# A change to a kernel

A Trainium2 kernel in Tile. Each change is traced through the code before it is run; then its result is given, and at the end why.

## The inputs

From the reference program:

~~~python
kernel_name = 'mk_seq_postln_d4_jaxref_r8_78e143'
~~~

The reference program's inputs, by name, type and shape:

~~~text
L0_attn_x: float32 [1, 1024, 256]
L0_attn_Wq: float32 [256, 2048]
L0_attn_Wk: float32 [256, 512]
L0_attn_Wv: float32 [256, 512]
L0_attn_Wo: float32 [2048, 256]
L0_attn_lam: float32 [16]
L0_ffn_Wr: float32 [256, 8]
L0_ffn_Wg: float32 [8, 256, 256]
L0_ffn_Wu: float32 [8, 256, 256]
L0_ffn_Wd: float32 [8, 256, 256]
L1_attn_Wq: float32 [256, 2048]
L1_attn_bq: float32 [2048]
L1_attn_Wk: float32 [256, 2048]
L1_attn_bk: float32 [2048]
L1_attn_Wv: float32 [256, 2048]
L1_attn_bv: float32 [2048]
L1_attn_Wo: float32 [2048, 256]
L1_attn_bo: float32 [256]
L1_ffn_w_gate_up: float32 [2048, 256]
L1_ffn_w_proj: float32 [256, 1024]
L2_attn_W_qkv: float32 [768, 256]
L2_attn_W_proj: float32 [256, 256]
L2_ffn_gate_W_packed: int32 [2048, 128]
L2_ffn_gate_scales: float32 [2048, 8]
L2_ffn_up_W_packed: int32 [2048, 128]
L2_ffn_up_scales: float32 [2048, 8]
L2_ffn_down_W_packed: int32 [256, 1024]
L2_ffn_down_scales: float32 [256, 64]
L3_attn_Wq: float32 [2048, 256]
L3_attn_Wk: float32 [512, 256]
L3_attn_Wv: float32 [512, 256]
L3_attn_Wo: float32 [256, 2048]
L3_attn_q_scale: float32 [128]
L3_attn_k_scale: float32 [128]
L3_ffn_router_w: float32 [64, 256]
L3_ffn_gate_up_proj: float32 [64, 128, 256]
L3_ffn_down_proj: float32 [64, 256, 64]
L3_ffn_shared_gate_w: float32 [64, 256]
L3_ffn_shared_up_w: float32 [64, 256]
L3_ffn_shared_down_w: float32 [256, 64]
L3_ffn_shared_expert_gate_w: float32 [1, 256]
~~~

## The kernel

This version passes the check below. Parts that the changes do not touch are left out, as marked.

~~~python
import math
from itertools import chain
from contextlib import ExitStack, contextmanager
import ml_dtypes
import numpy as np
import concourse.bass as bass
import concourse.tile as tile
from concourse import mybir
from concourse._compat import with_exitstack
from concourse.bass_types import dram_disjoint_views
from concourse.masks import make_causal_mask, make_identity
F32 = mybir.dt.float32
# ... lines 13 to 19 left out
P = 128
T = 1024
NT = T // P
D = 256
NC = D // P
HALF = 512
PAD = 64
NEG = -1e30
LN_EPS = 1e-5
E3 = 64
K3 = 8
REGION = T
ROW = D + 2 * K3 + E3
ALWAYS, MOST = 12, 60
class Kit:
    def __init__(self, ctx, tc):
        self.tc, self.nc = tc, tc.nc
        self.count = 0
        sizes = {
            "const": 1, "state": 1, "w": 10, "st": 16,
        }
        self.pools = {
            n: ctx.enter_context(tc.tile_pool(name=n, bufs=b)) for n, b in sizes.items()
        }
        self.later = []
        self.scattering = False
        self.pools["dram"] = ctx.enter_context(
            tc.tile_pool(name="dram", bufs=1, space=bass.MemoryType.DRAM)
        )
        self.constants()
    @contextmanager
    def scope(self, wide=2, **sizes):
        with ExitStack() as ctx:
            for n, b in sizes.items():
                self.pools[n] = ctx.enter_context(
                    self.tc.tile_pool(name=f"{n}_{self.count}", bufs=b, reuse_waits="tile")
# ... lines 56 to 66 left out
    def tile(self, pool, shape, dtype=F32, tag=None, bufs=None):
        self.count += 1
        tag = tag or pool
        return self.pools[pool].tile(
            list(shape), dtype, tag=tag, name=f"{tag}_{self.count}", bufs=bufs
        )
    def wide(self):
        return self.tile("wide", [P, 2 * HALF])
    def bank(self):
        return self.tile("bank", [P, HALF])
    def weights(self, shape, source):
        t = self.tile("w", shape)
        self.nc.sync.dma_start(out=t, in_=source)
        return t
# ... lines 81 to 114 left out
        self.xT = self.tile("state", [P, NC, PAD + T], tag="xT")
# ... lines 116 to 124 left out
    def in_order(self, transfers=False):
        e = mybir.EngineType
        engines = {e.PE, e.Activation, e.DVE, e.Pool}
        return self.tc.manual_schedule(engines=engines | {e.SP} if transfers else engines)
    def xcols(self, c, lo, n):
        return self.xT[:, c, PAD + lo : PAD + lo + n]
    def project(self, out, weight, lo, n):
        for c in range(NC):
            self.nc.tensor.matmul(
                out, lhsT=weight(c), rhs=self.xcols(c, lo, n), start=c == 0, stop=c == NC - 1
            )
    def project_rows(self, out, weight, lo, n=P):
# ... lines 137 to 141 left out
        ps = self.bank()
# ... lines 143 to 149 left out
        ps = ps.rearrange("p (c n) -> p c n", c=NC)
# ... lines 151 to 158 left out
        for half in range(2):
            self.norm_half(half)
    def norm_half(self, half):
        tiles = range(4 * half, 4 * half + 4)
# ... lines 163 to 208 left out
        probs = self.tile("p4", [P, 2 * HALF])
# ... lines 210 to 219 left out
        for lo in range(0, n, HALF):
# ... lines 221 to 232 left out
    def ffn(self, chunks, count, hidden, before=iter(()), lag=LAG):
        nc = self.nc
        acc = [self.wide() for _ in range(NC)]
        held = {}
        def add_up(i, half):
            size, gate, up, down, more = held[i] if half == 0 else held.pop(i)
# ... lines 239 to 261 left out
    def add_ffn(self, acc, half, scale=None):
        nc = self.nc
        yT = [self.tile("p4", [P, HALF]) for _ in range(NC)]
# ... lines 265 to 281 left out
class Pair:
    def __init__(self, k, blocks, on_pe=False):
        self.k, self.blocks, self.on_pe = k, blocks, on_pe
        self.width = 32 * sum(blocks)
        n = min(n for n in k.pt_bufs if n >= sum(blocks))
        self.pt = k.tile("pt", [P, 4, n * 32], tag=f"pt{n}", bufs=k.pt_bufs[n])
    def columns(self, slot):
        lo = 32 * self.blocks[0] if slot else 0
        return slice(lo, lo + 32 * self.blocks[slot])
    def turn(self, probs, slot):
        k, n = self.k, self.blocks[slot] * P
        if slot == 0:
            self.turned = k.tile("turned", [P, k.turned])[:, : 4 * self.width]
        squares = self.turned.rearrange("p (b r) -> p b r", b=4)[:, :, self.columns(slot)]
        k.nc.vector.transpose(
            squares.rearrange("p b (k q) -> p b k q", q=32),
            probs[:, :n].rearrange("p (k i b) -> p b k i", b=4, i=32),
        )
        if slot == 1:
            for a in range(4):
                k.nc.sync.dma_start(
                    out=self.pt[:, a, : self.width],
                    in_=self.turned[a * 32 : a * 32 + 32, :].rearrange("i (b r) -> i b r", b=4),
                )
# ... lines 306 to 308 left out
        for lo in range(0, blocks, 4):
# ... lines 310 to 319 left out
    def values(self, out, value, b, last):
        first = b >= self.blocks[0]
        lo = 32 * self.blocks[0] if first else 0
        rhs = self.pt[:, :, lo + b * 32 : lo + b * 32 + 32]
        if not first:
            rhs = self.pt[:, :, : 64 * self.blocks[0]].rearrange("p a (s r) -> p s a r", s=2)
            rhs = rhs[:, :, :, b * 32 : b * 32 + 32]
        out = out[:, P:] if first else out
        self.k.nc.tensor.matmul(
            out.rearrange("p (a q) -> p a q", q=32) if first
            else out.rearrange("p (s a q) -> p s a q", s=2, q=32),
            lhsT=value, rhs=rhs, start=b == 0, stop=last,
# ... lines 332 to 334 left out
class Pipe:
    lag = 5
    depth = 1
    def __init__(self, k, base, slope, more):
        self.k, self.base, self.slope, self.more = k, base, slope, more
        self.pairs = 0
        self.soon = []
        self.turning = []
        self.first, self.rest, self.queued, self.left = [], [], [], 0.0
# ... lines 344 to 366 stand in the diff
            if pair.on_pe:
                self.turning.append(pair.turn_on_pe(probs, slot))
            else:
                pair.turn(probs, slot)
        for waiting in self.soon, self.queued:
            for q in waiting:
                q[0] -= 1
            while waiting and waiting[0][0] <= 0:
                self.rest.append(waiting.pop(0)[1])
    def turn_on(self):
        measure = next(self.turning[0], None)
        if measure is None:
            self.turning.pop(0)
        return measure or 0.0
    def step(self):
        while self.rest:
            measure = next(self.rest[0], None)
            if measure is not None:
                return measure
            self.rest.pop(0)
    def reach(self, pairs):
        while self.pairs < pairs:
            self.left -= self.step()
    def fill(self, beat=None):
# ... lines 391 to 398 stand in the diff
                self.left -= measure
                since += measure
            if beat and since > BEAT:
                since = 0.0
# ... lines 403 to 412 stand in the diff
    nc = k.nc
    k.near, k.near_first = (k.tile("mask", [P, 2, P], BF16, tag=n) for n in ("near", "near_first"))
    mask = k.tile("mask", [P, P])
    for h in range(2):
        rows = slice(h * 64, h * 64 + 64)
        nc.gpsimd.memset(mask, 0.0)
        for first in range(2):
            sides = ((h * 64 - 1, 1, -1), (PAD - h * 64, -1, 1))
            for base, step, mult in ((-PAD, 1, 0),) if first else sides:
# ... lines 422 to 425 left out
            for b in range(2):
                if first == 0:
                    nc.gpsimd.tensor_copy(k.near[rows, b], mask[rows])
                if first == 0 or b == 0:
                    nc.gpsimd.tensor_copy(k.near_first[rows, b], mask[rows])
    k.same = k.tile("mask", [P, P], BF16, tag="same")
# ... lines 432 to 437 left out
def attn0(k, a):
# ... lines 439 to 464 left out
    def rotated(weight, half, first, second, scale):
        parts = []
# ... lines 467 to 486 left out
    def operands(g, half):
# ... lines 488 to 493 left out
        if heads:
            cols = slice(PAD + half * HALF, PAD + (half + 1) * HALF)
            own = [slice(j * 64, j * 64 + 64) for j in range(2)]
# ... lines 497 to 520 left out
    k.moe_rows = k.tile("dram", [T, D], tag="moe_rows")
# ... lines 522 to 538 left out
        ps = k.bank()[:, :16].rearrange("p (t e) -> p t e", t=2)
# ... lines 540 to 559 left out
        ps = k.bank()
# ... lines 561 to 572 left out
        for _ in operands(*runs[0]):
            pass
        units = [(g, t) for g in range(4) for t in range(NT)]
# ... lines 576 to 648 left out
    by = total.rearrange("p (r f b) -> p r f b", r=2, f=2)
    factor, sums, norm = (st[:, 2 + i, :4].rearrange("p (r b) -> p r b", r=2) for i in range(3))
# ... lines 651 to 667 left out
    norm = st[:, 4, :4]
# ... lines 669 to 679 left out
    for at in range(4):
# ... lines 681 to 715 left out
    gu = k.tile("gu", [P, 8, NC, 512])
    wd = k.tile("wd", [P, 8, NC, D])
    rows = k.moe_rows
    results = k.tile("dram", [blocks * P, D], tag="moe_results")
# ... lines 720 to 729 left out
        return k.tile("route", shape, dtype)
    before, all_ones = (k.tile("route", [P, P], BF16, tag=n, bufs=1) for n in ("before", "ones"))
# ... lines 732 to 736 left out
    count = k.tile("route", [P, P], I32, tag="count", bufs=1)
    nc.gpsimd.iota(count, pattern=[[1, P]], base=0, channel_multiplier=0)
    cols = k.tile("route", [P, P], tag="cols", bufs=1)
    nc.gpsimd.tensor_copy(cols, count)
    part = k.tile("route", [P, 1], I32, tag="part", bufs=1)
    nc.gpsimd.iota(part, pattern=[[1, 1]], base=0, channel_multiplier=1)
    place = k.tile("route", [P, 1], tag="place", bufs=1)
    nc.gpsimd.tensor_copy(place, part)
    mine = k.tile("route", [P, 2, NT, 8], tag="mine", bufs=1)
# ... lines 746 to 765 left out
    sums = [small([P, 16]) for _ in range(4)]
# ... lines 767 to 769 left out
    for i, by in enumerate((1, 2, 4)):
# ... lines 771 to 774 left out
    at = k.tile("route", [P, NT, 8], tag="at", bufs=1)
# ... lines 776 to 782 left out
    slot = small([P, 2 * NT])
    nc.vector.tensor_reduce(slot, mine.rearrange("p k t e -> p (k t) e"), axis=AX.X, op=ALU.add)
    slots = k.tile("const", [P, 2 * NT], I32, tag="slots")
    nc.vector.tensor_copy(slots, slot)
    column, block = small([P, 2 * NT], I32), small([P, 2 * NT], I32)
    nc.vector.tensor_scalar(column, slots, 127, None, ALU.bitwise_and)
    nc.vector.tensor_scalar(block, slots, 7, None, ALU.logical_shift_right)
    is_column = k.tile("route", [P, 2 * NT, P], BF16, tag="is_column", bufs=1)
    is_block = k.tile("route", [P, 2, NT, 2, blocks], BF16, tag="is_block", bufs=1)
    hit = k.tile("route", [P, 2, NT, blocks], tag="hit", bufs=1)
# ... lines 793 to 803 left out
    ps = k.bank()[:, : 2 * blocks].rearrange("p (i b) -> p i b", i=2)
# ... lines 805 to 814 left out
    passed = k.tile("route", [P, blocks, 7], tag="passed", bufs=1)
# ... lines 816 to 821 left out
    experts = k.tile("route", [P, blocks], I32, tag="experts", bufs=1)
# ... lines 823 to 825 left out
    tokens = k.tile("route", [P, blocks], I32, tag="tokens", bufs=1)
# ... lines 827 to 838 left out
        ps = k.bank()[:, :D]
# ... lines 840 to 843 left out
        xTs[b] = k.tile("xT", [P, NC, P])
        nc.vector.tensor_copy(xTs[b], two_transposes(taken_rows.pop(b)))
    def hidden(b):
        e = nc.tensor.value_load(experts[0:1, b : b + 1], min_val=0, max_val=7)
        ps, x = k.bank(), xTs.pop(b)
        for c in range(NC):
            nc.tensor.matmul(
                ps, lhsT=x[:, c, :], rhs=gu[:, bass.ds(e, 1), c, :],
                start=c == 0, stop=c == NC - 1,
            )
        s, h = k.tile("s", [P, D]), k.tile("h", [P, D])
        nc.scalar.activation(s, ps[:, :D], AF.Silu)
        nc.vector.scalar_tensor_tensor(h, s, 7.0, ps[:, D:], ALU.min, ALU.mult)
        hs[b] = e, h
    def turned_hidden(b):
        e, h = hs.pop(b)
        hTs[b] = e, k.tile("hT", [P, NC, P])
# ... lines 861 to 863 left out
        ps = k.bank()[:, :D]
# ... lines 865 to 889 left out
def attn1(k, a):
# ... lines 891 to 918 left out
    for _ in load(0):
# ... lines 920 to 925 left out
        ps = k.bank()[:, :256]
        k.project(ps, lambda c: wq[j // 4][:, c, (j % 4) * P : (j % 4 + 1) * P], g * 256, 256)
        out = queries[g].rearrange("p h (t j) -> p h t j", j=16)[:, :, :, j]
        ps = ps.rearrange("p (h t) -> p h t", h=4)
        nc.scalar.activation(out, ps, AF.Identity, bias=scaled_bq[:, j : j + 1], scale=scale)
# ... lines 931 to 933 left out
        ps, at = k.bank(), 4 * g + h
# ... lines 935 to 941 left out
        ps = k.bank()
# ... lines 943 to 961 left out
        while piece not in done:
# ... lines 963 to 977 left out
    units = [(g, h, half, s) for g in range(4) for h in range(4) for half in range(2) for s in range(4)]
# ... lines 979 to 992 left out
        count = 4 * half + 2 * pair + 2
# ... lines 994 to 1002 left out
        at = 4 * g + h
# ... lines 1004 to 1011 left out
    results, slots, prob = k.moe
# ... lines 1013 to 1024 left out
        at = t % 4
# ... lines 1026 to 1030 left out
    beside, now = ffn2_weights(k, a), [0, 0]
    pipe = Pipe(k, 1.85, 0.36, more)
    with k.in_order(transfers=True):
        for t in range(NT):
            two = k.tile("ot", [P, 2, D])
# ... lines 1036 to 1038 left out
        for t, count in ((0, 0), (2, 3), (4, 4), (6, 5)):
# ... lines 1040 to 1046 left out
        for count, (g, h, half, s) in enumerate(units):
# ... lines 1048 to 1071 left out
        for _ in pipe.drain():
            pass
        for _ in beside:
# ... lines 1075 to 1088 left out
    ps = k.bank()
    nc.tensor.matmul(ps, lhsT=k.blocks, rhs=size, start=True, stop=True)
# ... lines 1091 to 1099 left out
def ffn1_weights(k, a):
    k.ternary = []
    for j in range(2):
        for n in ("gate", "up", "down"):
            k.ternary.append(k.tile("dram", [P, 2, HALF], BF16, tag=f"ternary_{n}{j}"))
            for i in range(2):
                out = k.ternary[-1][:, i, :]
                if n == "down":
                    at = (4 * j + 2 * i) * P
                    rows = a["L1_ffn_w_proj"][at : at + 2 * P, :]
                    rows = rows.rearrange("(n p) h -> p n h", p=P)
                    yield ternary(k, rows, [P, 2, D], out)
                else:
# ... lines 1113 to 1134 stand in the diff
        for c in range(NC):
            for i, part in enumerate(xs):
                nc.tensor.matmul(
                    out, lhsT=weight[:, c, :], rhs=part[:, c, lo : lo + HALF],
                    start=c == i == 0, stop=c == i == 1,
                )
    def add_up(i, half):
        gate, up, down = tiles[i // 4 * 3 : i // 4 * 3 + 3]
        cols = slice(i % 4 * P, (i % 4 + 1) * P)
        down = down.rearrange("p a (b h) -> p (a b) h", b=2)[:, i % 4, :]
        g, u = k.bank(), k.bank()
        project(g, gate[:, :, cols], half * HALF)
        project(u, up[:, :, cols], half * HALF)
        s, h, square = (k.tile("t2", [P, HALF]) for _ in range(3))
        nc.scalar.activation(s, g, AF.Silu)
        nc.vector.tensor_tensor(h, s, u, ALU.mult)
        parts = [k.tile("t2", [P, HALF], F32R) for _ in range(2)]
        k.split2(h, *parts)
        total = squares[:, half * HALF : (half + 1) * HALF]
        if i == 0:
            nc.gpsimd.tensor_tensor(total, h, h, ALU.mult)
# ... lines 1156 to 1161 stand in the diff
                    acc[m][:, half * HALF : (half + 1) * HALF],
                    lhsT=down[:, m * P : (m + 1) * P], rhs=part,
                    start=i == n == 0, stop=i == 7 and n == 1,
                )
    def finish(half):
        ps = k.bank()[:, :4]
        for i in range(4):
            at = (4 * half + i) * P
            nc.tensor.matmul(
                ps[:, i : i + 1], lhsT=squares[:, at : at + P], rhs=k.ones, start=True, stop=True
            )
        norm = k.rsqrt(ps, 4, float(np.finfo(np.float32).eps), 1.0 / 1024)
        k.add_ffn(acc, half, norm)
    for i in range(8 + k.LAG):
# ... lines 1176 to 1179 left out
        if i == 7:
            finish(0)
    finish(1)
def attn2(k, a):
    nc = k.nc
    wq, wk, wv = (
        k.weights([P, NC, D], a[n].rearrange("(c p) f -> p c f", p=P))
# ... lines 1187 to 1223 left out
    found, ready = {}, set()
    projected, parts, placed, whole = {}, {}, {}, set()
    def project(*what):
        n, c, half = what
        projected[what] = k.bank()
        k.project(
            projected[what], lambda i: (wq, wk)[n][:, i, c * P : (c + 1) * P], half * HALF, HALF
        )
    def split_high(*what):
        parts[what] = [k.tile("parts", [P, HALF], F32R) for _ in range(2)]
# ... lines 1234 to 1246 left out
        ps = placed[n, ch, half] = k.wide().rearrange("p (i n) -> p i n", i=2)
# ... lines 1248 to 1275 left out
                to = k.tile("dram", [P, 4, HALF], tag=f"rows_{n}{c}")
# ... lines 1277 to 1282 left out
        for _ in range(3):
# ... lines 1284 to 1310 left out
        assert (ch, half) in ready
# ... lines 1312 to 1342 left out
        ps = k.wide()[:, :HALF]
        for s in range(4):
            nc.tensor.transpose(ps[:, s * P : (s + 1) * P], top[:, s, :], k.ident)
        high = k.tile("parts", [P, HALF], F32R, tag="high", bufs=1)
        tall = k.tile("parts", [P, HALF], F32R, tag="tall", bufs=2)
        nc.scalar.activation(high, ps, AF.Copy, scale=sides)
# ... lines 1349 to 1358 left out
        before = None
# ... lines 1360 to 1392 left out
        sums = k.tile("ot", [P, HALF])
# ... lines 1394 to 1400 left out
        for _ in range(4):
# ... lines 1402 to 1408 left out
        for _ in range(4):
            yield
        ps = k.wide()[:, :HALF]
        nc.tensor.matmul(ps, lhsT=pick, rhs=sums, start=True, stop=True)
# ... lines 1413 to 1423 left out
        for _ in range(2):
# ... lines 1425 to 1441 left out
        sums, inv = k.tile("ot", [P, HALF]), k.tile("ot", [P, HALF])
        outs.append(sums)
        nc.scalar.copy(sums, out)
        ps = k.bank()
        nc.tensor.matmul(ps, lhsT=pick, rhs=sums, start=True, stop=True)
# ... lines 1447 to 1455 left out
    with k.in_order():
        units = [(ch, half) for half in range(2) for ch in range(4)]
# ... lines 1458 to 1475 left out
        for _ in range(2):
# ... lines 1477 to 1494 left out
        beside = in_turn(second_half(), value_rows(1))
        for _ in range(3):
# ... lines 1497 to 1499 left out
        for ch, half in units:
# ... lines 1501 to 1518 left out
def ffn2_weights(k, a):
    nc = k.nc
    k.dequantized = []
    work = [(j, n) for j in range(4) for n in ("gate", "up", "down")]
# ... lines 1523 to 1550 left out
    for at, (j, n) in enumerate(work):
        after = work[at + 1] if at + 1 < len(work) else None
        k.dequantized.append(k.tile("dram", [P, 2, HALF], tag=f"decoded_{n}{j}"))
# ... lines 1554 to 1578 left out
                scales = load_scales(*after)
            yield
def ffn2(k, a):
# ... lines 1582 to 1588 stand in the diff
            down = down.rearrange("p i (n h) -> p i n h", n=2)
            for n in range(2):
                for i in range(2):
                    units = slice(n * 256 + i, (n + 1) * 256, 2)
                    yield (
                        P, lambda c, w=gate, s=units: w[:, c, s],
                        lambda c, w=up, s=units: w[:, c, s], down[:, i, n, :], None,
                    )
    def hidden(g, u, half, more):
        t, h = (k.tile("t2", [P, HALF]) for _ in range(2))
        nc.scalar.activation(t, g, AF.Square)
        nc.vector.tensor_scalar(t, t, 0.044715, 1.0, ALU.mult, ALU.add)
        nc.vector.tensor_tensor(t, g, t, ALU.mult)
        nc.scalar.activation(t, t, AF.Tanh, scale=0.7978845608028654)
        nc.vector.scalar_tensor_tensor(h, t, 1.0, g, ALU.add, ALU.mult)
        nc.vector.scalar_tensor_tensor(h, h, 0.5, u, ALU.mult, ALU.mult)
        return h
    k.ffn(chunks(), 16, hidden)
def attn3(k, a):
# ... lines 1608 to 1627 left out
    for _ in load(0):
# ... lines 1629 to 1632 left out
    before, all_ones = (
        book[:, n : n + 64].bitcast(BF16) for n in (202, 266)
    )
    k.book, k.base, k.gate = book, base, book[:, 330:338]
# ... lines 1637 to 1643 left out
    def close(t, n, rstd=None):
        at = t % 4
# ... lines 1646 to 1648 left out
        work = k.tile("w", [P, 2 * HALF])
# ... lines 1650 to 1664 left out
        ps = k.bank()[:, : NC * n * P].rearrange("p (c n) -> p c n", c=NC)
# ... lines 1666 to 1684 left out
        low, total, inv, gate = (st[:, i, :] for i in range(4))
# ... lines 1686 to 1794 left out
    def make_factors(g, half):
        sums, ps = added.pop((g, half)), k.bank()
# ... lines 1797 to 1829 left out
    def more():
# ... lines 1831 to 1874 left out
    with k.in_order(transfers=True):
        for at, (g, b) in enumerate(turns):
# ... lines 1877 to 1887 left out
            if True:
                ensure(make_factors, g, b // 4)
                for h in range(4):
                    if h % 2 == 0:
                        pipe.reach(at * 2 + h // 2 - 4)
                        pair = Pair(k, (b + 1, b + 1), on_pe=(g, h) == (3, 2))
                    pipe.unit(
# ... lines 1895 to 1907 left out
            close_on()
        k.drained = True
        while k.closing or sending:
            close_on()
        k.scattering = False
class Shared:
    def __init__(self, k, gate_up, down):
        self.k, self.gate_up, self.down = k, gate_up, down
        self.h = k.tile("shared", [P, HALF])
    def project(self, j):
        ps = self.k.bank()
        for c in range(NC):
            for half in range(2):
                self.k.nc.tensor.matmul(
                    ps[64 * half : 64 * half + 64, :],
                    lhsT=self.gate_up[:, c, 64 * j : 64 * j + 64],
                    rhs=self.k.xcols(c, half * HALF, HALF), start=c == 0, stop=c == NC - 1,
                )
        return ps
    def gate(self):
        self.k.nc.scalar.activation(self.h, self.project(0), AF.Silu)
    def up(self):
        self.k.nc.vector.tensor_tensor(self.h, self.h, self.project(1), ALU.mult)
    def add(self):
        k = self.k
        for t in range(4):
            ys = k.wide()
            for half in range(2):
                rows = slice(64 * half, 64 * half + 64)
                k.nc.tensor.matmul(
                    ys[:, half * HALF : half * HALF + D],
                    lhsT=self.h[rows, t * P : (t + 1) * P], rhs=self.down[rows, :],
                    start=True, stop=True,
                )
            for half in range(2):
                at = 4 * half + t
                k.nc.vector.scalar_tensor_tensor(
                    k.x[:, at, :], ys[:, half * HALF : half * HALF + D], k.gate[:, at : at + 1],
                    k.x[:, at, :], ALU.mult, ALU.add,
                )
def more_blocks(k, ids, column):
    nc = k.nc
    def small(shape, dtype=F32):
        return k.tile("route", shape, dtype)
    sums = [small([P, 32 + E3]) for _ in range(2)]
    for t in sums:
        nc.vector.memset(t[:, :32], 0.0)
    many, number, count = small([P, E3], I32), small([P, E3]), small([P, E3])
    nc.vector.tensor_scalar(many, k.base, -98.0, None, ALU.add)
    nc.vector.scalar_tensor_tensor(count, ids, -float(REGION), many, ALU.mult, ALU.add)
    nc.vector.tensor_scalar(many, count, 0.0, None, ALU.max)
    nc.vector.tensor_scalar(many, many, 5, None, ALU.logical_shift_right)
    nc.vector.tensor_copy(number, many)
    nc.vector.tensor_copy(sums[0][:, 32:], number)
    for i, by in enumerate((1, 2, 4, 8, 16, 32)):
        a, b = sums[i % 2], sums[1 - i % 2]
        nc.vector.tensor_tensor(b[:, 32:], a[:, 32:], a[:, 32 - by : 32 + E3 - by], ALU.add)
    ends = sums[0][:, 32:]
    shape = [P, 2, E3]
    passed = k.tile("route", shape, tag="passed", bufs=1)
    columns = k.tile("two", [P, 2])
# ... lines 1969 to 1990 left out
    where = k.tile("route", [1, 64, 8], I32, tag="where", bufs=1)
# ... lines 1992 to 2003 left out
    keys = k.tile("route", [P, 64], tag="keys", bufs=1)
    nc.vector.tensor_copy(keys, ps)
    longest = k.tile("route", [1, 1], I32, tag="longest", bufs=1)
    nc.vector.tensor_copy(longest, ends[:1, E3 - 1 :])
    odd, sides = small([P, 64], I32), k.tile("route", [P, 64, 2], tag="sides", bufs=1)
    nc.vector.tensor_copy(odd, keys)
    nc.vector.tensor_scalar(odd, odd, 1, None, ALU.bitwise_and)
    nc.vector.tensor_copy(sides[:, :, 1], odd)
    nc.vector.tensor_scalar(sides[:, :, 0], sides[:, :, 1], 0.0, None, ALU.is_equal)
    return where, keys, sides, longest
def ffn3(k, a):
    nc = k.nc
    shared = k.weights([P, NC, P], a["L3_ffn_shared_gate_up"].rearrange("(c p) f -> p c f", p=P))
    shared_down = k.tile("w", [P, D])
    for half in range(2):
        nc.sync.dma_start(out=shared_down[64 * half : 64 * half + 64, :], in_=a["L3_ffn_shared_down"])
    table = k.tile("route", [P, E3 + 1 + E3 + MOST], tag="table", bufs=1)
    nc.sync.dma_start(out=table, in_=a["L3_ffn_table"])
    ids, column, spare = table[:, :E3], table[:, E3 : E3 + 1], table[:, E3 + 1 :]
    gu = k.tile("gu", [P, 32, 2, NC, P])
    wd = k.tile("wd", [P, 32, D])
    def weights_for(lo):
        for n in (lo, lo + 2):
            nc.sync.dma_start(
                out=gu[:, n : n + 2].rearrange("p e h c n -> p (e h c n)"),
                in_=a["L3_ffn_gate_up"][:, n * 512 : (n + 2) * 512],
            )
        nc.sync.dma_start(
# ... lines 2032 to 2038 stand in the diff
    regions = k.table.rearrange("(e r) w -> e r w", r=REGION)
    rows, few, xTs, hs, found = {}, {}, {}, {}, {}
    def load(group):
        kind, g = group
        xr = rows[group] = k.tile("xr", [P, 4, ROW])
        if kind == "own":
            step = 4 if g else 2
            for lo in range(0, 4, step):
                at = 4 * g + lo
                nc.sync.dma_start(
# ... lines 2049 to 2056 stand in the diff
            _, at = nc.values_load_multi_w_load_instructions(
                where[:, q, :4], engines=[mybir.EngineType.SP], min_val=0,
                max_val=E3 * REGION - 32,
                skip_runtime_bounds_check_because="they are clamped where they are made",
            )
            for j in range(4):
                nc.sync.dma_start(
                    out=xr[32 * j : 32 * j + 32, i, :], in_=k.table[bass.ds(at[j], 32), :]
                )
    def fetch(unit):
        (kind, g), i = unit
        if kind == "own":
            return
        q = 2 * g + i
        first, second = few[q] = [k.tile("w", [P, 4, D]) for _ in range(2)]
        ids_of = {}
        for e in (mybir.EngineType.DVE, mybir.EngineType.Activation):
            _, ids_of[e] = nc.values_load_multi_w_load_instructions(
                where[:, q, 4:], engines=[e], min_val=0, max_val=E3 - 1,
                skip_runtime_bounds_check_because="they are clamped where they are made",
            )
        for j, e in enumerate(ids_of[mybir.EngineType.DVE]):
            nc.vector.tensor_copy(
                first[:, j, :],
                gu.rearrange("p g h c n -> p (g h) (c n)")[:, bass.ds(e, 1), :].rearrange(
# ... lines 2082 to 2089 left out
    def find(group):
        kind, g = group
        n = 4 if kind == "own" else 2
        xr = rows[group][:, :n, :]
        here = slice(n * g, n * g + n)
        mine = ids[:, here] if kind == "own" else keys[:, here]
        waste = (spare if kind == "own" else spare[:, E3:])[:, here]
        eq = k.tile("sel", [P, n, K3])
        at, off, index = (k.tile("sel", [P, n]) for _ in range(3))
        index = index.bitcast(I32)
        nc.vector.tensor_tensor(
            eq, xr[:, :, D : D + K3].bitcast(I32),
            mine.unsqueeze(2).to_broadcast([P, n, K3]), ALU.is_equal,
        )
        nc.vector.tensor_tensor(eq, xr[:, :, D + K3 : D + 2 * K3], eq, ALU.mult)
        nc.vector.tensor_reduce(at, eq, axis=AX.X, op=ALU.add)
        nc.vector.scalar_tensor_tensor(off, at, 0.0, waste, ALU.is_equal, ALU.mult)
        nc.vector.scalar_tensor_tensor(index, at, -1.0, off, ALU.add, ALU.add)
        combs = xr[:, :, D + 2 * K3 :]
        if kind == "own":
            scales = [combs[:, i, n * g + i : n * g + i + 1] for i in range(n)]
        else:
            shape = [P, n, E3]
            picked, scale = k.tile("picked", shape), k.tile("sel", [P, n])
            nc.vector.tensor_tensor(
                picked, ids.unsqueeze(1).to_broadcast(shape),
                mine.unsqueeze(2).to_broadcast(shape), ALU.is_equal,
            )
            nc.vector.tensor_tensor(picked, picked, combs, ALU.mult)
            nc.vector.tensor_reduce(scale, picked, axis=AX.X, op=ALU.add)
            scales = [scale[:, i : i + 1] for i in range(n)]
        found[group] = index, scales
    def turn(unit):
        (kind, g), i = unit
        n = 2 if kind == "own" else 1
        xr = rows[kind, g][:, n * i : n * i + n, :]
        ps = k.bank()[:, : NC * n * P].rearrange("p (c h n) -> p c h n", c=NC, h=n)
        for c in range(NC):
            for h in range(n):
                nc.tensor.transpose(ps[:, c, h, :], xr[:, h, c * P : (c + 1) * P], k.ident)
        xTs[unit] = k.tile("xT", [P, NC, 2, P])
        nc.vector.tensor_copy(xTs[unit][:, :, :n, :], ps)
    def hidden(unit):
        (kind, g), i = unit
        xT, ps = xTs.pop(unit), k.bank()
        if kind == "own":
            for way in range(2):
                for c in range(NC):
                    for e in range(2):
                        nc.tensor.matmul(
                            ps[64 * e : 64 * e + 64, way * P : (way + 1) * P],
                            lhsT=gu[:, 2 * g + i, e, c, 64 * way : 64 * way + 64],
                            rhs=xT[:, c, e, :], start=c == 0, stop=c == NC - 1,
                        )
            s = k.tile("s", [P, P])
            hs[unit] = k.tile("hT", [P, P])
            nc.scalar.activation(s, ps[:, :P], AF.Silu)
            nc.vector.tensor_tensor(hs[unit], s, ps[:, P : 2 * P], ALU.mult)
            return
        h = hs[unit] = k.tile("h", [P, 2, 64])
        ps = ps[:, :P]
        for c in range(NC):
            for j in range(4):
                part = slice(32 * j, 32 * j + 32)
                nc.tensor.matmul(
                    ps[part, :], lhsT=xT[:, c, 0, part],
                    rhs=few[2 * g + i][0][:, j, c * P : (c + 1) * P],
                    start=c == 0, stop=c == NC - 1,
                )
        s = k.tile("s", [P, 2, 64])[:, 0, :]
        nc.scalar.activation(s, ps[:, :64], AF.Silu)
        for r in range(2):
            nc.vector.scalar_tensor_tensor(
                h[:, r, :], s, sides[:, 2 * g + i, r : r + 1], ps[:, 64:], ALU.mult, ALU.mult
            )
    def turn_hidden(unit):
# ... lines 2166 to 2169 left out
        hs[unit] = k.tile("hT", [P, P])
        nc.scalar.copy(hs[unit], ps)
    def down(unit):
        (kind, g), i = unit
        hT, ys, yt = hs.pop(unit), k.wide(), k.tile("y", [P, 2, D])
        index, scales = found[kind, g]
        halves = [slice(64 * h, 64 * h + 64) for h in range(2)]
        ys = ys.rearrange("p (r n) -> p r n", r=2)
        if kind == "own":
            for h, half in enumerate(halves):
                nc.tensor.matmul(
                    ys[:, h, :D], lhsT=hT[half, :], rhs=wd[half, 2 * g + i, :],
                    start=True, stop=True,
                )
            for h in range(2):
                at = 2 * i + h
                nc.scalar.activation(
                    yt[:, h, :], ys[:, h, :D], AF.Copy, scale=scales[at]
# ... lines 2188 to 2190 left out
        for j in range(4):
            part = slice(32 * j, 32 * j + 32)
            nc.tensor.matmul(
                ys[part, 0, :D], lhsT=hT[:, part], rhs=few[2 * g + i][1][:, j, :],
                start=True, stop=True,
            )
        nc.scalar.activation(yt[:, 0, :], ys[:, 0, :D], AF.Copy, scale=scales[i])
        k.scatter(views, index[:, i : i + 1], yt[:, 0, :])
    AHEAD = 2
    def run(groups):
        units = [(group, i) for group in groups for i in range(2)]
        for group in groups[:AHEAD]:
            load(group)
# ... lines 2204 to 2211 stand in the diff
            if at + 2 < len(units):
# ... lines 2213 to 2223 stand in the diff
                    turn_hidden(unit)
            for unit in units[at - 2 : at - 1] if at > 1 else ():
                if unit[0][0] != "own":
                    down(unit)
    with k.in_order(transfers=True):
        shared = Shared(k, shared, shared_down)
        where, keys, sides, longest = more_blocks(k, ids, column)
        shared.gate()
# ... lines 2232 to 2243 stand in the diff
    def load(t, lo=0, n=K3):
        if lo == 0:
# ... lines 2246 to 2256 stand in the diff
        for n in range(K3 + 1):
            nc.tensor.matmul(
                y, lhsT=k.ident, rhs=rs[t][:, n - 1, :] if n else k.x[:, t, :], start=n == 0,
                stop=n == K3,
            )
    def measure(t):
        six, two = k.tile("st", [P, 6]), k.tile("st", [P, 2])
        nc.vector.bn_stats(six, ys[t])
        nc.vector.bn_aggr(two, six)
        root = k.tile("st", [P, 1])
        nc.scalar.activation(root, two[:, 1:], AF.Sqrt, bias=k.eps[LN_EPS])
        stats[t], roots[t] = two, root
    def finish(t):
        root, shift, z = roots[t], k.tile("st", [P, 1]), k.tile("z", [P, D])
        nc.vector.reciprocal(root, root)
        nc.vector.scalar_tensor_tensor(shift, stats[t][:, :1], -1.0, root, ALU.mult, ALU.mult)
        nc.scalar.activation(z, ys[t], AF.Identity, bias=shift, scale=root)
        nc.sync.dma_start(out=k.out[t * P : (t + 1) * P, :], in_=z)
    with k.in_order(transfers=True):
        for t in range(NT - 1):
# ... lines 2277 to 2311 stand in the diff
    ffn3: dict(gu=1, wd=1, route=6, two=5, shared=1, xr=4, xT=2, sel=12, picked=1, s=2, h=2, hT=3, y=5),
    add_results: dict(r=8, z=8),
}
@with_exitstack
def four_layers(ctx: ExitStack, tc: tile.TileContext, a, out):
    k = Kit(ctx, tc)
    k.out = out
    nc = tc.nc
    nc.sync.dma_start(out=k.x, in_=a["L0_attn_x"].rearrange("(t p) d -> p t d", p=P))
    for stage in STAGES:
        with k.scope(**SCOPES[stage]):
            mine = {ffn0: (), attn1: (), ffn1: (), ffn2: (), attn2: (0, 2), attn3: (0, 2), ffn3: (), add_results: ()}
# ... lines 2324 to 2335 left out
def laid_out(inputs):
# ... lines 2337 to 2362 left out
    gate_up = a.pop("L3_ffn_gate_up_proj").reshape(32, 2, 2, 64, NC, P)
    a["L3_ffn_gate_up"] = gate_up.transpose(5, 0, 1, 4, 2, 3).reshape(P, 64 * D)
    lane = np.arange(P, dtype=np.float32)[:, None]
    experts = np.arange(E3, dtype=np.float32)[None, :]
# ... lines 2367 to 2374 left out
    down = a.pop("L3_ffn_down_proj").transpose(0, 2, 1)
# ... lines 2376 to 2395 left out
~~~

## The check

Each version is built for the chip and then run in the instruction-level simulator with its race detector on. The run must end, and the outputs must be finite and agree with the reference within bounds. A version can fail by a data race, a semaphore race, a deadlock, NaN or inf, wrong values, a read of memory that it has not written, or a refusal by the build. The simulator fills memory that was never written with NaN and refuses most reads of bytes that still belong to an earlier tile. Tile gives a tile its slot at its first write; tiles of one tag take their slots in the order in which the code first writes them, while other ready work may be reordered; a deadlock over slots is found when the kernel is built.

## Change 1, to the kernel above

~~~diff
--- before.py
+++ after.py
@@ -344,23 +344,26 @@
     def then(self, steps):
         self.queued.append([self.lag, steps])
     def unit(self, query, key, blocks, pair, slot, scale=None, masked=False):
-        k = self.k
-        before = self.norm()
+        k, ready = self.k, len(self.first) >= self.depth
+        self.turn_all()
+        if self.depth == 1:
+            self.norm()
+        before = self.first.pop(0) if ready else None
         sc = k.scores(query, key, blocks * P, masked)
         probs, inv = k.exp_scores(sc, blocks * P, scale, masked)
+        self.norm()
         self.first.append([(probs, blocks * P, inv), pair, slot, False])
         self.turn(before)
         self.left = max(self.left, -self.base) + self.base + (self.slope - P * COLUMN) * blocks
-    def norm(self):
+    def turn_all(self):
         while self.turning:
             self.left -= self.turn_on()
-        full = len(self.first) >= self.depth
-        for at, unit in enumerate(self.first):
-            if not unit[3] and (at == 0 and full or unit[1].on_pe):
+    def norm(self):
+        for unit in self.first:
+            if not unit[3]:
                 self.k.norm_probs(*unit[0])
                 unit[3] = True
         self.k.catch_up()
-        return self.first.pop(0) if full else None
     def turn(self, before):
         if before:
             (probs, _, _), pair, slot, _ = before
@@ -391,8 +394,7 @@
         since = 0.0
         while self.left > 0:
             measure = self.step() or self.more()
-            while self.turning:
-                self.left -= self.turn_on()
+            self.turn_all()
             if measure is None:
                 self.left = 0.0
             else:
@@ -403,10 +405,9 @@
                 beat()
     def drain(self):
         while self.first or self.queued or self.rest or self.soon:
-            self.depth = min(self.depth, len(self.first)) or 1
-            self.turn(self.norm() if self.first else None)
-            while self.turning:
-                self.turn_on()
+            self.norm()
+            self.turn(self.first.pop(0) if self.first else None)
+            self.turn_all()
             while self.step():
                 yield
 def window_masks(k):
@@ -1113,22 +1114,26 @@
                     at = (j + (2 if n == "up" else 0)) * 512
                     rows = a["L1_ffn_w_gate_up"][i * P : (i + 1) * P, at : at + 512]
                     yield ternary(k, rows, [P, 512], out)
-def clear_rows(k, experts):
+def clear_rows(k):
     k.table = k.tile("dram", [E3 * REGION, ROW], tag="table")
     k.places = dram_disjoint_views(k.table, NT * K3)
-    zero = k.tile("zero", [P, REGION // P * ROW])
-    k.nc.gpsimd.memset(zero, 0.0)
-    for e in experts:
+    k.uncleared = list(range(E3))
+def clear_more(k, zero, count):
+    for e in k.uncleared[:count]:
         rows = k.table[e * REGION : (e + 1) * REGION, :]
         k.nc.gpsimd.dma_start(
             out=rows.rearrange("(p r) w -> p (r w)", p=P), in_=zero
         )
+    del k.uncleared[:count]
 def ffn1(k, a):
     nc = k.nc
     tiles = [k.reload(t, F32R) for t in k.ternary]
     xs = [k.tile("parts", [P, NC, T], F32R) for _ in range(2)]
     for t in range(0, NT, 2):
         k.transpose_two(t, parts=xs)
+    clear_rows(k)
+    zero = k.tile("zero", [P, REGION // P * ROW])
+    nc.gpsimd.memset(zero, 0.0)
     squares = k.tile("p4", [P, T])
     acc = [k.wide() for _ in range(NC)]
     def project(out, weight, lo):
@@ -1156,6 +1161,7 @@
         else:
             nc.scalar.activation(square, h, AF.Square)
             nc.gpsimd.tensor_tensor(total, total, square, ALU.add)
+            clear_more(k, zero, 1)
         for m in range(NC):
             for n, part in enumerate(parts):
                 nc.tensor.matmul(
@@ -1582,7 +1588,9 @@
     nc = k.nc
     for t in (4, 6):
         k.transpose_two(t, split=True)
-    clear_rows(k, range(E3))
+    zero = k.tile("zero", [P, REGION // P * ROW])
+    nc.gpsimd.memset(zero, 0.0)
+    clear_more(k, zero, E3)
     def chunks():
         for j in range(4):
             gate, up, down = (k.reload(t) for t in k.dequantized[3 * j : 3 * j + 3])
@@ -2032,7 +2040,7 @@
             out=wd[:, lo : lo + 4],
             in_=a["L3_ffn_down"][lo * P : (lo + 4) * P, :].rearrange("(e p) n -> p e n", p=P),
         )
-    for lo in range(0, 24, 4):
+    for lo in range(0, 16, 4):
         weights_for(lo)
     results = k.results = k.tile("dram", [NT * P * K3 + (E3 + MOST) * P, D], tag="results")
     views = dram_disjoint_views(results, E3 + MOST)
@@ -2049,8 +2057,8 @@
                     out=xr[:, lo : lo + step, :],
                     in_=regions[at : at + step, :P, :].rearrange("e p w -> p e w"),
                 )
-            if g in (1, 3):
-                weights_for(22 + 2 * g)
+            if 1 < g < 6:
+                weights_for(8 + 4 * g)
             return
         for i in range(2):
             q = 2 * g + i
@@ -2204,8 +2212,6 @@
         for unit in units[:2]:
             fetch(unit)
         turn(units[0])
-        hidden(units[0])
-        find(units[0][0])
         for at in range(len(units) + 2):
             if at % 2 == 0 and at // 2 + AHEAD < len(groups):
                 load(groups[at // 2 + AHEAD])
@@ -2213,11 +2219,12 @@
                 fetch(units[at + 2])
             if at + 1 < len(units):
                 turn(units[at + 1])
-            if 0 < at < len(units):
+            if at < len(units):
                 if at % 2 == 0:
                     find(units[at][0])
                 hidden(units[at])
-            for unit in units[at - 1 : at] if at else ():
+            own = [unit for unit in units[:1] if unit[0][0] == "own"]
+            for unit in own if at == 0 else [unit for unit in units[at - 1 : at] if unit not in own]:
                 if unit[0][0] == "own":
                     down(unit)
                 else:
@@ -2232,12 +2239,13 @@
         own = [((g + 0.5) / 16, ("own", g)) for g in range(16)]
         more = [((9 * (g + 0.5) / (ALWAYS // 2) + 7) / 16, ("more", g)) for g in range(ALWAYS // 2)]
         run([group for _, group in sorted(own + more)])
-        shared.up()
-        shared.add()
     many = nc.values_load(longest, min_val=0, max_val=4 * MOST)
     with k.tc.If(many > 4 * ALWAYS):
         with k.in_order(transfers=True):
             run([("more", g) for g in range(ALWAYS // 2, MOST // 2)])
+    with k.in_order(transfers=True):
+        shared.up()
+        shared.add()
 def add_results(k, a):
     nc = k.nc
     rs, ys, stats, roots = {}, {}, {}, {}
@@ -2246,11 +2254,11 @@
             rs[t] = k.tile("r", [P, K3, D])
         source = k.results[t * P * K3 : (t + 1) * P * K3, :].rearrange("(p r) d -> p r d", r=K3)
         nc.sync.dma_start(out=rs[t][:, lo : lo + n, :], in_=source[:, lo : lo + n, :])
-    def sums(t, e):
+    def sums(t):
         r, y = rs[t], k.x[:, t, :]
         for n in (4, 2, 1):
-            e.tensor_tensor(r[:, :n, :], r[:, :n, :], r[:, n : 2 * n, :], ALU.add)
-        e.tensor_tensor(y, r[:, 0, :], y, ALU.add)
+            nc.vector.tensor_tensor(r[:, :n, :], r[:, :n, :], r[:, n : 2 * n, :], ALU.add)
+        nc.vector.tensor_tensor(y, r[:, 0, :], y, ALU.add)
         ys[t] = y
     def sums_on_pe(t):
         y = ys[t] = k.bank()[:, :D]
@@ -2277,35 +2285,23 @@
             load(t)
         for lo, n in ((0, 4), (4, 2), (6, 2)):
             load(NT - 1, lo, n)
-        for t in (1, 4, 7):
+        for t in (1, 3, 5, 7):
             sums_on_pe(t)
-        for t in (2, 5):
-            sums(t, nc.gpsimd)
-        sums(0, nc.vector)
-        measure(0)
-        measure(1)
-        finish(0)
-        sums(3, nc.vector)
-        finish(1)
-        measure(2)
-        measure(3)
-        finish(2)
-        finish(3)
-        measure(4)
-        sums(6, nc.vector)
-        finish(4)
-        measure(6)
-        measure(5)
-        finish(6)
-        measure(7)
-        finish(5)
-        finish(7)
+        last = None
+        for t in (0, 2, 1, 4, 3, 6, 5, 7):
+            if t % 2 == 0:
+                sums(t)
+            measure(t)
+            if last is not None:
+                finish(last)
+            last = t
+        finish(last)
 STAGES = (attn0, ffn0, attn1, ffn1, attn2, ffn2, attn3, ffn3, add_results)
 SCOPES = {
     attn0: dict(wide=2, mask=1, rope=1, k=6, v=16, q=4, t=4, e=3, diff=4, turned=2, pt=3, ot=3),
     ffn0: dict(wide=0, gu=1, wd=1, route=8, rows=6, xT=3, s=3, h=3, hT=3, y=4, prep=1),
     attn1: dict(q=2, k=5, v=11, pt=2, p4=2, turned=2, ot=7, bv=1, prep=1),
-    ffn1: dict(p4=4, t2=15, parts=2),
+    ffn1: dict(p4=4, t2=15, parts=2, zero=1),
     attn2: dict(wide=3, q=4, k=4, v=2, pt=3, ot=6, tops=2, parts=6),
     ffn2: dict(p4=3, t2=8, zero=1),
     attn3: dict(q=12, k=4, v=8, pt=2, p4=4, turned=2, ot=3, t2=4),
~~~

### Trace

1. Inventory in diff order.
   - `Pipe.unit`/`norm`: `norm` is split into `turn_all` and `norm`. The pop moves into `unit`, and a second `norm` follows `exp_scores`. This touches `p4` probs and the `inv` tiles.
   - `fill`: an inline loop becomes `turn_all`.
   - `drain`: no depth reset; it now runs norm, pop, turn.
   - `clear_rows`: it makes the DRAM `table` and its views. `clear_more` issues the zeroing DMAs.
   - `ffn1`: gains a `zero` tile, its memset, and one clear per `add_up` with i > 0.
   - `ffn2`: has its own `zero` and clears the rest.
   - `ffn3` weights: four chunks first, four more at loads g = 2..5.
   - `run`: first `hidden`/`find` move into the loop, and the first own `down` comes earlier.
   - `shared.up`/`add`: moved after the If.
   - `add_results`: four sums on PE, four on VectorE, in a new order.
   - `SCOPES`: ffn1 gets `zero=1`.

2. Pipe at depth 1, is every popped unit normalised? Unit 0: `ready` is false, `norm` sees an empty list, u0 is appended with False. Unit 1: `ready` is true and `self.norm()` runs before the pop because `self.depth == 1`, so u0 is normalised and popped. Scores and exp for u1 follow, the second `norm` sees an empty list, u1 is appended, and `turn(u0)` runs. Middle trips repeat this.

3. Pipe at depth 2. Unit 0 appends u0 raw. Unit 1 runs `norm` after exp, which normalises u0, then appends u1. Unit 2: `ready` with length 2, pops u0, already normalised. In general a pop needs at least two entries here, and only the newest can be raw. A switch from depth 2 to 1 is covered by the early `norm`. Probs still live at `exp_scores` are the same set as before, since the old code also popped before `k.scores`, so `p4` demand is unchanged.

4. Does `drain` turn anything raw? It calls `self.norm()` over all of `first`, then pops one. With `first` empty it passes None, and `turn` tests `if before`. The on_pe pair is normalised before its pop too, and `turn_all` runs afterwards. What `catch_up` flushes is in left-out lines; the old order ran `norm_probs` before it, and that order holds inside `norm`.

5. Table clearing. `add_up` reaches the `else` for i = 1..7 with half 0 and 1: 14 calls of `clear_more(k, zero, 1)`. Each takes `k.uncleared[:1]`, then `del` removes it: regions 0..13. ffn2 calls with count 64 on a 50-element list: regions 14..63. All 64 are written before attn3 scatters and ffn3 reads. `zero` is written by its memset before the first DMA, and nothing writes it again. The DMA shape is [P, 8*336] on both sides.

6. Might `zero` from ffn1 be overwritten by attn2 tiles while a Pool-queue DMA still reads it? The DMA is an accessor of the tile, whose release depends on all accessors, and scope pools are made with `reuse_waits="tile"`. That closes it. `k.table` sits in the kernel-wide `dram` pool, so it outlives ffn1.

7. SBUF in ffn1: p4 16384, t2 30720, parts 16384, zero 10752 bytes, together 74240. The `w` tag adds 40960 at 4096 per tile and the printed x and xT about 16.9 KB, so roughly 132 KB plus constants. ffn3 alone has 64 KB of `gu` and 32 KB of `wd` next to the same persistent pools, so constants cannot be large enough to fill the usable 208 KiB. Space is not tight.

8. Expert weights: initial lo = 0, 4, 8, 12; then `8 + 4 * g` gives 16, 20, 24, 28. All 32 pairs are covered. Own group 8 first reads index 16, loaded with group 2. The dynamic reads need everything: the first more group has key 7.75/16 = 0.484, after own 7 at 0.469, so it is position 8, fetched around trip 14. Own 5 is loaded at trip 6. The writes precede every dynamic read in code order.

9. `run`, first trips with own groups. Before the loop: turn(u0). at=0: load group 2, turn(u1), find(group 0), hidden(u0), down(u0). The two xT tiles fit `xT=2`; turn(u2) at at=1 waits for hidden(u0), already issued. at=1: hidden(u1), and the list excludes u0, so no second down or pop. at=2: find(group 1), hidden(u2), down(u1). Last trip at=len: down of the last unit if own, otherwise its turn_hidden, with the down at len+1. For the If run `own` is empty: at=1 turn_hidden(u0), at=2 down(u0), so no `found` or `hs` lookup precedes its maker.

10. Slots in `run`. Group n's xr is last used at trip 2n+2, where group n+3 is loaded into `xr=4`: n..n+3 are four tiles, and group n+4 waits only on issued work. The next finds take at most 5 `sel` tiles each, within 12. No cycle.

11. Holding `shared` and `shared_down` across the If: they keep two of ten `w` slots. Each more unit takes two and lives from fetch (two trips ahead) to its down two trips after `hidden`, so units at-2 through at+2 overlap at a fetch. `fetch(units[at + 2])` is issued before down(u at-2), giving five units, ten tiles.

12. Step 11 counts ten tiles: does that matter? At trip `at`, `units[at - 2 : at - 1]` is downed at the end of the trip, after the fetch of at+2. Live at the fetch: at-2, at-1, at, at+1, at+2, ten tiles with eight slots. Yet `first` of u(at-2) ended at its `hidden`, two trips earlier, and `first` of at-1 one trip earlier. So the live tiles are `second` of five units and `first` of at, at+1, at+2: eight. With the two shared tiles that makes exactly ten. The first run already reaches this only if five consecutive units are more units; there, own groups mostly interleave (keys 0.484, 0.578, 0.672), so it does not.

13. Steady trip in the If: the fetch needs two new tiles, live before are `second` of at-2..at+1 (4), `first` of at, at+1 (2), shared 2: eight, plus two is ten. It fits with no wait on a later instruction. Should `k.book` also be in `w`, it would not fit, but its pool is in a left-out line; ffn3 reads it as `k.base` and `k.gate`.

14. `shared.up`/`add` after the If: `self.h` was written by `gate`; xT and `k.gate` have no printed writer in ffn3. `k.x` is updated before add_results reads it. The If body does not touch `k.x`.

15. `add_results`: PE tiles t = 1, 3, 5, 7 take four `bank` tiles. With wide=2 the `bank` tag has four slots. t = 0, 2, 4, 6 get VectorE sums before their measure. Order 0,2,1,4,3,6,5,7 covers all, finish lags by one, and the last is `finish(7)`. Four `st` tiles per t fit in 16, `r=8` holds all loads. VectorE statistics on PSUM and ScalarE reads are legal, and one tile's accesses are ordered by Tile.

16. Weighing: no printed line fails. The riskiest point is the `w` tag during the If run, now holding two shared tiles; the count in step 13 closes at exactly ten, resting on `first` being released at `hidden`. Residual risk lies in the unseen pool of `book` and in `catch_up`. The forecast is a pass.

Verdict before the run: it passes the check (chance of passing: 77 in 100).

### Result

The version deadlocked.

~~~text
DeadlockException: Deadlock detected!
Tile w_3991_16676 (needed by I-16619, BassTileConditionalBlock from kernel.py::2243) is waiting for a slot of tag 'w' of pool 'w' (bufs=10); only 3 of that tag's slots are held (by w_2583_10659, w_3485_14320, w_3486_14322), but this control-flow block can't start until as many are free as its body uses.
If the tiles on a line above must be live at the same time, raise bufs= for their tag or give some of them another tag.
  line 2388, in kernel: with tile.TileContext(nc) as tc:
~~~

## Trying a fix

The message says that the If block of `ffn3` cannot start: its body needs its `w` slots free together, and three tiles already hold slots of `bufs=10`. Two, w_3485_14320 and w_3486_14322, fit `shared` and `shared_down`, made one after the other; w_2583_10659 is likely the `book` behind `k.gate`. The body's `fetch` has five `second` and three `first` tiles live, eight at its running peak, which is already more than the seven free. Step 13 left this case open. The moved `shared.up()` and `shared.add()` set it off: they read all three after the block, so no release can precede it. A repair must end those reads before the If. More `w` slots would cost SBUF in every stage, and a new tag for the shared weights would leave `book` held, so the two calls go back.

~~~diff
--- before.py
+++ after.py
@@ -2240,11 +2240,10 @@
         more = [((9 * (g + 0.5) / (ALWAYS // 2) + 7) / 16, ("more", g)) for g in range(ALWAYS // 2)]
         run([group for _, group in sorted(own + more)])
+        shared.up()
+        shared.add()
     many = nc.values_load(longest, min_val=0, max_val=4 * MOST)
     with k.tc.If(many > 4 * ALWAYS):
         with k.in_order(transfers=True):
             run([("more", g) for g in range(ALWAYS // 2, MOST // 2)])
-    with k.in_order(transfers=True):
-        shared.up()
-        shared.add()
 def add_results(k, a):
     nc = k.nc
~~~

The last reads of the three held tiles now precede the If, so all ten `w` slots can be free when its body, with eight live tiles, starts. The calls stand where the passing kernel had them, so they add no slot or byte. The remaining risk is a fault that the deadlock hid: the early `down` and later weight loads in `run`, the four `bank` tiles of `add_results`, or the `zero` tile of `ffn1`. A pass is likely. Chance of passing: 86 in 100.

The patched version passed the check.

The run confirms that the If can start once the reads of the shared work precede it; the patched version was not run on a chip. The patch cures the fault and gives up the later place of `shared.up()` and `shared.add()`. The message does not give the body's need: eight is the running peak. A new tag for the two shared weights alone, dismissed because `book` stays held, would leave nine slots for a body that uses two `w` tiles in each of 48 units, not the ten that the repair frees; new tags for all three might do. So "A repair must end those reads before the If" was too strong. That `book` holds a `w` slot is a guess at a left-out line.

## Why change 1 failed

The deciding rule is the message's own: the block "can't start until as many are free as its body uses". A tile whose read cannot be moved ahead of the block (here `up` and `add` write `bank` and `wide` tiles, which take their slots after the block's) has its last use after it, so its slot cannot come free first, and neither can go before the other. Before the change, `shared.up()` and `shared.add()` closed the first `in_order` section, so those reads came before the If.

On a chip. The build stops while the instructions are being ordered, so no program exists and nothing reaches a chip.

The trace in hindsight. Steps 12 and 13 reached the right tag, but their count of held tiles is false. They set two held tiles beside the body's eight, and step 13 said "It fits with no wait on a later instruction". The message lists three held tiles, which with the counted peak of eight is already eleven for ten slots; and the message asks for as many free as the body uses, which here, with two `w` tiles for each of 48 units, is all ten slots, more than that peak. They also did not apply the rule that the block needs its slots before it starts, and that the body claims no more than the running peak was assumed.

Step 13 also named a doubt, "Should `k.book` also be in `w`, it would not fit", yet step 16 kept the count of two held tiles, said that it "closes at exactly ten" and forecast a pass. Step 14 listed `k.gate` only as data to be read. The printed `k.book, k.base, k.gate = book, base, book[:, 330:338]` shows that the moved `add` keeps another tile alive across the block as well, whatever its pool. The other recounted figures hold: 74240 bytes in ffn1, the 14 clears, and the `xr` and `sel` slots.

To carry over. When work is moved past a Tile `If`, list every tile it still reads, slices such as `k.gate` included. Take the slots of those that the block's body does not itself use, and of any other such tile that is live across the block, off the tag's bufs before comparing with what the body uses (here, with two `w` tiles for each of 48 units, all ten slots), since by the message the block starts only when that many are free at once.
